# A change to a kernel

A Trainium2 kernel in Tile for eight cores. Each change is traced through the code before it is run; then its result is given, and at the end why.

## The inputs

From the reference program:

~~~python
kernel_name = 'mk_macaron_d2_jaxref_r8_38b5b1'
~~~

The reference program's inputs, by name, type and shape, before any split over the cores:

~~~text
L0_attn_x: bfloat16 [8, 256, 128]
L0_attn_w_q: bfloat16 [128, 128]
L0_attn_w_k: bfloat16 [128, 128]
L0_attn_w_v: bfloat16 [128, 128]
L0_attn_w_o: bfloat16 [128, 128]
L0_ffn_W_in: bfloat16 [128, 128]
L0_ffn_in_norm_w: bfloat16 [128]
L0_ffn_Wr: bfloat16 [8, 128]
L0_ffn_expert_bias: bfloat16 [8]
L0_ffn_Wg: bfloat16 [8, 512, 128]
L0_ffn_Wu: bfloat16 [8, 512, 128]
L0_ffn_Wd: bfloat16 [8, 128, 512]
L0_ffn_enorm_w: bfloat16 [8, 128]
L0_ffn_out_norm_w: bfloat16 [128]
L0_ffn_W_out: bfloat16 [128, 128]
L1_attn_W_uv: bfloat16 [128, 256]
L1_attn_W_o: bfloat16 [128, 128]
L1_attn_rpe_in_w: bfloat16 [1, 32]
L1_attn_rpe_hid_w: bfloat16 [3, 32, 32]
L1_attn_rpe_ln_g: bfloat16 [3, 32]
L1_attn_rpe_ln_b: bfloat16 [3, 32]
L1_attn_rpe_out_w: bfloat16 [32, 128]
L1_attn_decay_gamma: bfloat16 [128]
L1_ffn_W_r: bfloat16 [128, 128]
L1_ffn_W_k: bfloat16 [128, 128]
L1_ffn_W_v: bfloat16 [128, 128]
L1_ffn_mu_r: bfloat16 [128]
L1_ffn_mu_k: bfloat16 [128]
~~~

## The kernel

This version passes the check below.

~~~python
import numpy as np
import ml_dtypes
import concourse.bass as bass
from concourse import mybir
F32 = mybir.dt.float32
BF = mybir.dt.bfloat16
I32 = mybir.dt.int32
U32 = mybir.dt.uint32
ALU = mybir.AluOpType
ACT = mybir.ActivationFunctionType
AX = mybir.AxisListType
LN_EPS = 1e-5
RMS_EPS = float(np.finfo(np.float32).eps)
SCALE = 8 ** -0.5
V_SCALE, SUM_MIN, SUM_MAX = 2.0 ** -20, 1e-33, 1e31
def input_shard_spec():
    return {"L0_attn_x": (("core_a", "core_b", "hbm"), None, None)}
def _consts():
    n = np.arange(256)[:, None].astype(np.float64)
    f = np.arange(256)[None, :] + 0.5
    th = 2 * np.pi * n * f / 512
    C, S = np.cos(th), np.sin(th)
    fwd = np.concatenate([C, -S], axis=1)
    inv = np.concatenate([C, -S], axis=1).T / 256.0
    bf = ml_dtypes.bfloat16
    fwd = fwd.reshape(128, 1024)
    inv = inv.reshape(4, 128, 128, 2).transpose(1, 0, 3, 2).reshape(128, 1024)
    big = np.concatenate([fwd, inv], axis=1).astype(bf)
    p = np.arange(128)
    ncol = np.stack([2 * p, 2 * p + 1], axis=1)
    mask = np.stack([((p % 32) // 8 == j) for j in range(4)], axis=1)
    iota8 = np.tile(np.arange(8), (128, 1))
    f32c = np.concatenate([ncol, mask, iota8], axis=1).astype(np.float32)
    return big, f32c
def kernel(tc, ins, outs):
    nc = tc.nc
    out = outs[0]
    bigc, f32c = _consts()
    bigc_d = nc.inline_tensor(bigc, name="bigc")
    f32c_d = nc.inline_tensor(f32c, name="f32c")
    V, A, G, T, S = nc.vector, nc.scalar, nc.gpsimd, nc.tensor, nc.sync
    with tc.sbuf_pool(name="w", bufs=1) as wp, tc.sbuf_pool(name="sm", bufs=2) as sm, \
            tc.sbuf_pool(name="act", bufs=3) as ap_, tc.psum_pool(name="ps", bufs=4) as pp:
        def ps(shape, dt=F32, tag="g"):
            return pp.tile(shape, dt, name="ps_" + tag, tag=tag, bufs={"g": 2, "u": 3, "y": 2, "o": 1}[tag])
        x = wp.tile([128, 2, 128], F32, name="x")
        xb = wp.tile([128, 2, 128], BF, name="xb")
        S.dma_start(out=xb[:], in_=ins["L0_attn_x"][0].rearrange("(p c) d -> p c d", c=2))
        cf = wp.tile([128, f32c.shape[1]], F32, name="cf")
        cb = wp.tile([128, bigc.shape[1]], BF, name="cb")
        w_n = wp.tile([128, 9, 128], BF, name="w_n")
        wr_n = wp.tile([8, 128], BF, name="wr_n")
        rows = wp.tile([8, 128], BF, name="rows")
        ncol, mask, iota8 = cf[:, 0:2], cf[:, 2:6], cf[:, 6:14]
        Fwd = cb[:, 0:1024].rearrange("p (c f) -> p c f", c=2)
        Inv = cb[:, 1024:2048].rearrange("p (t n) -> p t n", t=4)
        A.dma_start(out=w_n[:, 0, :], in_=ins["L0_ffn_W_in"][:, :])
        A.dma_start(out=cf[:], in_=f32c_d[:, :])
        tc.keep_in_program_order(A.preload_act_table(ACT.Silu))
        idf_t = wp.tile([128, 128], F32, name="idf")
        idb_t = wp.tile([128, 128], BF, name="idb")
        idf, idb = idf_t[:], idb_t[:]
        G.memset(idf, 0.0)
        G.affine_select(out=idf, in_=idf, compare_op=ALU.not_equal, fill=1.0, base=0, pattern=[[-1, 128]],
                        channel_multiplier=1)
        V.tensor_copy(idb, idf)
        ebias = wp.tile([128, 8], BF, name="ebias")
        hidb = wp.tile([32, 3, 32], BF, name="hidb")
        outw = wp.tile([32, 128], BF, name="outw")
        lngb = wp.tile([128, 6, 32], BF, name="lngb")
        winb = wp.tile([128, 1, 32], BF, name="winb")
        gmr = wp.tile([1, 128], BF, name="gmr")
        for o_, i_ in ((rows[0:1, :], ins["L0_ffn_in_norm_w"][None, :]),
                       (wr_n[:], ins["L0_ffn_Wr"][:, :]),
                       (ebias[:], ins["L0_ffn_expert_bias"][:].partition_broadcast(128)),
                       (winb[:], ins["L1_attn_rpe_in_w"][:, :].partition_broadcast(128)),
                       (lngb[:, 0:3, :], ins["L1_attn_rpe_ln_g"][:, :].partition_broadcast(128)),
                       (lngb[:, 3:6, :], ins["L1_attn_rpe_ln_b"][:, :].partition_broadcast(128)),
                       (hidb[:], ins["L1_attn_rpe_hid_w"].rearrange("l f o -> f l o")),
                       (outw[:], ins["L1_attn_rpe_out_w"][:, :]),
                       (gmr[:], ins["L1_attn_decay_gamma"][None, :])):
            G.dma_start(out=o_, in_=i_)
        gT, uT, dT = [], [], []
        enw = wp.tile([128, 8, 128], BF, name="enw")
        for e in range(4):
            g_ = wp.tile([128, 8, 128], BF, name=f"wgT{e}")
            u_ = wp.tile([128, 8, 128], BF, name=f"wuT{e}")
            d_ = wp.tile([128, 4, 256], BF, name=f"wdT{e}")
            for t_, nme in ((g_, "L0_ffn_Wg"), (u_, "L0_ffn_Wu")):
                S.dma_start_transpose(t_[:].rearrange("p c f -> p (c f)"),
                                      ins[nme][2 * e:2 * e + 2].rearrange("e f d -> (e f) d"))
            S.dma_start_transpose(d_[:], ins["L0_ffn_Wd"][2 * e:2 * e + 2].rearrange("e d f -> (e d) f"))
            gT.append(g_); uT.append(u_); dT.append(d_)
            if e == 0:
                S.dma_start(out=enw[:], in_=ins["L0_ffn_enorm_w"][:, :].partition_broadcast(128))
        for i, nme in enumerate(["L0_ffn_out_norm_w", "L1_ffn_mu_r", "L1_ffn_mu_k"]):
            S.dma_start(out=rows[1 + i:2 + i, :], in_=ins[nme][None, :])
        S.dma_start(out=cb[:, 0:2048], in_=bigc_d[:, 0:2048])
        for i, nme in enumerate(["L0_ffn_W_out", "L0_attn_w_q", "L0_attn_w_k", "L0_attn_w_v", "L0_attn_w_o",
                                 "L1_ffn_W_r", "L1_ffn_W_k", "L1_ffn_W_v"]):
            S.dma_start(out=w_n[:, 1 + i, :], in_=ins[nme][:, :])
        wuv = wp.tile([128, 256], BF, name="wuv")
        S.dma_start(out=wuv[:], in_=ins["L1_attn_W_uv"][:, :])
        wo1 = wp.tile([128, 128], BF, name="wo1")
        S.dma_start(out=wo1[:], in_=ins["L1_attn_W_o"][:, :])
        mhalf = wp.tile([128, 64], F32, name="mhalf")
        G.memset(mhalf[:], -0.5)
        onesd = wp.tile([128, 2], BF, name="onesd")
        G.memset(onesd[:], 1.0 / 128)
        V.tensor_copy(x[:], xb[:])
        wst = sm.tile([128, 6], F32, name="wst")
        wmv = sm.tile([128, 2], F32, name="wmv")
        wic = sm.tile([128, 128], F32, name="wic")
        V.bn_stats(wst[:], w_n[:, 0, :])
        V.bn_aggr(wmv[:], wst[:])
        V.tensor_scalar(wic[:], w_n[:, 0, :], wmv[:, 0:1], None, ALU.subtract)
        wip = ps([128, 128], tag="g")
        T.transpose(wip[:], wic[:], idf)
        w_inT = wp.tile([128, 128], F32, name="w_inT")
        A.copy(w_inT[:], wip[:])
        pwr = ps([128, 16], BF, "g")
        T.transpose(pwr[:, 0:8], wr_n[:], idb[0:8, 0:8])
        wrT = wp.tile([128, 8], F32, name="wrT")
        A.copy(wrT[:], pwr[:, 0:8])
        T.transpose(pwr[:, 8:9], rows[0:1, :], idb[0:1, 0:1])
        cols = wp.tile([128, 4], F32, name="cols")
        gmc = wp.tile([128, 1], F32, name="gmc")
        T.transpose(pwr[:, 10:11], gmr[:], idb[0:1, 0:1])
        inwc = wp.tile([128, 1], F32, name="inwc")
        A.copy(inwc[:], pwr[:, 8:9])
        A.copy(gmc[:], pwr[:, 10:11])
        inw = inwc[:]
        onw, mur, muk = (cols[:, i:i + 1] for i in range(1, 4))
        onwh = wp.tile([128, 1], F32, name="onwh")
        mur1 = wp.tile([128, 2], F32, name="mur1")
        W = {}
        def tr4(g0, names, tag):
            tp = ps([128, 4, 128], BF, tag)
            wt = wp.tile([128, 4, 128], BF, name="wt%d" % g0)
            for i in range(4):
                T.transpose(tp[:, i, :], w_n[:, g0 + i, :], idb)
            V.tensor_copy(wt[:], tp[:])
            for i in range(4):
                W[names[i]] = wt[:, i, :]
        def scaled(src, sc, nme):
            o = wp.tile([128, 128], BF, name=nme)
            V.tensor_scalar_mul(o[:], src, sc)
            W[nme] = o[:]
        def weights_a():
            tr4(1, ("w_outT", "wqT", "wkT", "wvT"), "g")
            pc = ps([128, 8], BF, "g")
            T.transpose(pc[:, 0:4], rows[0:4, :], idb[0:4, 0:4])
            V.tensor_copy(cols[:], pc[:, 0:4])
            V.tensor_scalar_mul(onwh[:], onw, 0.5)
            scaled(W["w_outT"], onwh[:], "w_outS")
        def weights_b():
            tr4(5, ("woT", "wr", "wk", "wv"), "y")
            V.tensor_scalar(mur1[:], cols[:, 2:4], -1.0, 1.0, ALU.mult, ALU.add)
            scaled(W["wr"], mur, "wrA"), scaled(W["wr"], mur1[:, 0:1], "wrB")
            scaled(W["wk"], muk, "wkA"), scaled(W["wk"], mur1[:, 1:2], "wkB")
            scaled(W["wv"], 0.25, "wvR")
            cj = wp.tile([128, 128], BF, name="cj")
            V.tensor_scalar_add(cj[:], idb, -1.0 / 128)
            wp_ = ps([128, 128], tag="y")
            T.matmul(wp_[:], cj[:], wuv[:, 128:256], start=True, stop=True)
            wvc = wp.tile([128, 128], BF, name="wvc")
            V.tensor_copy(wvc[:], wp_[:])
            W["wvc"] = wvc[:]
        def rsqrt(o, i, eps):
            shp = list(o.shape)
            V.tensor_scalar_add(o, i, eps)
            n = int(np.prod(shp[1:]))
            e_ = mhalf[:, 0:n]
            if len(shp) == 3:
                e_ = e_.rearrange("p (a b) -> p a b", a=shp[1])
            return G.tensor_tensor(o, o, e_, ALU.pow)
        Tr2 = wp.tile([128, 4, 128], F32, name="Tr2")
        TiN = wp.tile([128, 4, 128], F32, name="TiN")
        def position_kernel():
            def silu2(o, src, shape):
                th = sm.tile(shape, F32, name="th_rpe%d" % shape[0])
                A.activation(th[:], src, ACT.Tanh, scale=0.5)
                V.scalar_tensor_tensor(o, th[:], 1.0, src, ALU.add, ALU.mult)
            def normed(h, i):
                st = sm.tile([128, 2, 6], F32, name="st_r")
                mv = sm.tile([128, 2, 2], F32, name="mv_r")
                rs = sm.tile([128, 2], F32, name="rs_r")
                hn = sm.tile([128, 2, 32], F32, name="hn_r")
                hb = sm.tile([128, 2, 32], BF, name="hb_r")
                for c in range(2):
                    V.bn_stats(st[:, c, :], h[:, c, :])
                for c in range(2):
                    V.bn_aggr(mv[:, c, :], st[:, c, :])
                rsqrt(rs[:], mv[:, :, 1], 4 * LN_EPS)
                for c in range(2):
                    V.tensor_scalar(hn[:, c, :], h[:, c, :], mv[:, c, 0:1], rs[:, c:c + 1], ALU.subtract, ALU.mult)
                V.tensor_mul(hn[:], hn[:], lngb[:, i:i + 1, :].to_broadcast([128, 2, 32]))
                V.tensor_add(hb[:], hn[:], lngb[:, 3 + i:4 + i, :].to_broadcast([128, 2, 32]))
                return hb
            gp = wp.tile([128, 256], F32, name="gp")
            g2 = wp.tile([128, 8], F32, name="g2")
            A.activation(g2[:, 0:1], gmc[:], ACT.Tanh, scale=0.5)
            V.tensor_scalar(g2[:, 0:1], g2[:, 0:1], 0.005, 0.995, ALU.mult, ALU.add)
            G.memset(gp[:, 0:1], 1.0)
            for k in range(8):
                w_ = 1 << k
                V.tensor_scalar_mul(gp[:, w_:2 * w_], gp[:, 0:w_], g2[:, k:k + 1])
                if k < 7:
                    V.tensor_mul(g2[:, k + 1:k + 2], g2[:, k:k + 1], g2[:, k:k + 1])
            h0 = sm.tile([128, 2, 32], F32, name="h0_rpe")
            for c in range(2):
                V.tensor_scalar_mul(h0[:, c, :], winb[:, 0, :], ncol[:, c:c + 1])
            h = sm.tile([128, 2, 32], F32, name="h_rpe")
            silu2(h[:], h0[:], [128, 2, 32])
            hb = normed(h, 0)
            yield
            for i in range(3):
                hp = ps([32, 2, 128], BF, "y")
                for c in range(2):
                    T.transpose(hp[:, c, :], hb[:, c, :], idb)
                hT = sm.tile([32, 2, 128], BF, name="hT_r")
                V.tensor_copy(hT[:], hp[:])
                yield
                if i < 2:
                    op = ps([128, 2, 32], tag="y")
                    for c in range(2):
                        T.matmul(op[:, c, :], hT[:, c, :], hidb[:, i, :], start=True, stop=True)
                    h = sm.tile([128, 2, 32], F32, name="h_rpe")
                    silu2(h[:], op[:], [128, 2, 32])
                    hb = normed(h, i + 1)
                else:
                    op = ps([32, 2, 128], tag="g")
                    T.matmul(op[:], hidb[:, i, :], hT[:], start=True, stop=True)
                    h = sm.tile([32, 2, 128], BF, name="h3_rpe")
                    silu2(h[:], op[:], [32, 2, 128])
                yield
            tp = ps([128, 256], tag="g")
            T.matmul(tp[:], outw[:], h[:], start=True, stop=True)
            td = sm.tile([128, 256], BF, name="td")
            V.scalar_tensor_tensor(td[:].rearrange("d (c p) -> d c p", c=2), tp[:].rearrange("d (c p) -> d c p", c=2),
                                   0.5, gp[:].rearrange("d (p c) -> d c p", c=2), ALU.mult, ALU.mult)
            yield
            tq = ps([128, 2, 128], BF, "g")
            for c in range(2):
                T.transpose(tq[:, c, :], td[:, 128 * c:128 * c + 128], idb)
            tdec = sm.tile([128, 2, 128], BF, name="tdec")
            V.tensor_copy(tdec[:], tq[:])
            yield
            tf = ps([128, 4, 128], tag="g")
            for t in range(4):
                for c in range(2):
                    T.matmul(tf[:, t, :], Fwd[:, c, 128 * t:128 * t + 128], tdec[:, c, :], start=c == 0, stop=c == 1)
            A.copy(Tr2[:, 0:2, :], tf[:, 0:2, :])
            A.mul(TiN[:, 0:2, :], tf[:, 2:4, :], -1.0)
            A.copy(TiN[:, 2:4, :], tf[:, 2:4, :])
            G.tensor_copy(Tr2[:, 2:4, :], Tr2[:, 0:2, :])
        def layernorm_T(x, dt, hold=False, ret_rstd=False):
            st = sm.tile([128, 2, 6], F32, name="st")
            mv = sm.tile([128, 2, 2], F32, name="mv")
            rstd = sm.tile([128, 2], F32, name="rstd")
            z = sm.tile([128, 2, 128], dt, name="z" + dt.name)
            for c in range(2):
                V.bn_stats(st[:, c, :], x[:, c, :])
                V.bn_aggr(mv[:, c, :], st[:, c, :])
            last = rsqrt(rstd[:], mv[:, :, 1], LN_EPS)
            if hold:
                tc.hold_ready_signals([list(range(8))], behind=last.ins)
            p_ = ps([128, 2, 128], dt, "y")
            for c in range(2):
                V.tensor_scalar(z[:, c, :], x[:, c, :], mv[:, c, 0:1], rstd[:, c:c + 1], ALU.subtract, ALU.mult)
                T.transpose(p_[:, c, :], z[:, c, :], idf if dt == F32 else idb)
            return (p_, rstd) if ret_rstd else p_
        def new_x():
            return sm.tile([128, 2, 128], F32, name="xr")
        def moe(x, xb_in=None, hook=None):
            st = sm.tile([128, 2, 6], F32, name="st")
            mv = sm.tile([128, 2, 2], F32, name="mv")
            ve = sm.tile([128, 2], F32, name="ve")
            if xb_in is None:
                xp = ps([128, 2, 128])
            else:
                xp = ps([128, 2, 128], BF)
            zT = sm.tile([128, 2, 128], F32, name="zTf")
            for c in range(2):
                T.transpose(xp[:, c, :], (x if xb_in is None else xb_in)[:, c, :], idf if xb_in is None else idb)
            A.copy(zT[:], xp[:])
            for c in range(2):
                V.bn_stats(st[:, c, :], x[:, c, :])
                V.bn_aggr(mv[:, c, :], st[:, c, :])
            V.tensor_scalar(ve[:], mv[:, :, 1], LN_EPS, RMS_EPS, ALU.add, ALU.mult)
            ri = sm.tile([128, 2], F32, name="ri")
            hs = sm.tile([128, 2, 128], F32, name="hs")
            sq = sm.tile([128, 2, 128], BF, name="sqh")
            hT = sm.tile([128, 256], BF, name="hT")
            hTf = sm.tile([128, 256], F32, name="hTf")
            hps = [ps([128, 128], tag="u") for _ in range(2)]
            for c in range(2):
                T.matmul(hps[c][:], zT[:, c, :], w_inT[:], start=True, stop=True)
                A.activation(sq[:, c, :], hps[c][:], ACT.Square, scale=128 ** -0.5, accum_out=ri[:, c:c + 1])
            G.tensor_add(ri[:], ri[:], ve[:])
            G.tensor_tensor(ri[:], ri[:], mhalf[:, 0:2], ALU.pow)
            hts = [ps([128, 128], tag="y") for _ in range(2)]
            for c in range(2):
                V.tensor_scalar_mul(hs[:, c, :], hps[c][:], ri[:, c:c + 1])
                T.transpose(hts[c][:], hs[:, c, :], idf)
            V.tensor_scalar_mul(hT[:, 0:128], hts[0][:], inw)
            A.mul(hT[:, 128:256], hts[1][:], inw)
            V.tensor_scalar_mul(hTf[:, 128:256], hts[1][:], inw)
            A.mul(hTf[:, 0:128], hts[0][:], inw)
            gt = sm.tile([128, 2, 8], F32, name="gt")
            def router():
                lp = ps([128, 2, 8])
                for c in range(2):
                    T.matmul(lp[:, c, :], hTf[:, 128 * c:128 * c + 128], wrT[:], start=True, stop=True)
                lg = sm.tile([128, 2, 8], F32, name="lg")
                lb = sm.tile([128, 2, 8], F32, name="lb")
                V.tensor_copy(lg[:], lp[:])
                G.tensor_add(lb[:], lg[:], ebias[:, None, :].to_broadcast([128, 2, 8]))
                m8 = sm.tile([128, 2, 8], F32, name="m8")
                ix = sm.tile([128, 2, 8], U32, name="ix")
                ixf = sm.tile([128, 2, 8], F32, name="ixf")
                for c in range(2):
                    V.max(m8[:, c, :], lb[:, c, :])
                    V.max_index(ix[:, c, :], m8[:, c, :], lb[:, c, :])
                G.tensor_copy(ixf[:], ix[:])
                o1 = sm.tile([128, 2, 8], F32, name="o1")
                o2 = sm.tile([128, 2, 8], F32, name="o2")
                D = sm.tile([128, 2, 8], F32, name="D")
                M = sm.tile([128, 2, 8], F32, name="M")
                io = iota8[:, None, :].to_broadcast([128, 2, 8])
                V.tensor_tensor(o1[:], io, ixf[:, :, 0:1].to_broadcast([128, 2, 8]), ALU.is_equal)
                V.tensor_tensor(o2[:], io, ixf[:, :, 1:2].to_broadcast([128, 2, 8]), ALU.is_equal)
                G.tensor_sub(D[:], o1[:], o2[:])
                G.tensor_add(M[:], o1[:], o2[:])
                dl = sm.tile([128, 2, 8], F32, name="dl")
                G.tensor_mul(dl[:], D[:], lg[:])
                ds = sm.tile([128, 2], F32, name="ds")
                V.reduce_sum(ds[:], dl[:], AX.X)
                A.activation(ds[:], ds[:], ACT.Tanh, scale=0.5)
                G.tensor_mul(gt[:], D[:], ds[:, :, None].to_broadcast([128, 2, 8]))
                G.tensor_add(gt[:], gt[:], M[:])
                G.tensor_scalar_mul(gt[:], gt[:], 0.5)
            ot = ps([128, 256], tag="o")
            ss = sm.tile([128, 8, 2], F32, name="ss")
            act, yps, tmps = {}, {}, {}
            def gate_up(e, hf):
                gp = ps([128, 2, 256])
                up = ps([128, 2, 256], tag="u")
                for w, o in ((gT, gp), (uT, up)):
                    for j in range(2):
                        T.matmul(o[:, j, :], w[e // 2][:, 4 * (e % 2) + 2 * hf + j, :], hT[:], start=True, stop=True)
                return gp, up
            def silu_mul(e, hf, gp, up):
                sg = ap_.tile([128, 2, 256], BF, name="sg")
                A.activation(sg[:], gp[:], ACT.Silu)
                V.tensor_mul(act[e][:, 2 * hf:2 * hf + 2, :], sg[:], up[:])
            def down(e):
                yps[e] = yp = ps([128, 2, 128], tag="y")
                for c in range(2):
                    for k in range(4):
                        T.matmul(yp[:, c, :], act[e][:, k, 128 * c:128 * c + 128],
                                 dT[e // 2][:, k, 128 * (e % 2):128 * (e % 2) + 128], start=k == 0, stop=k == 3)
            def squares(e):
                for c in range(2):
                    junk = ap_.tile([128, 128], BF, name="junk")
                    A.activation(junk[:], yps[e][:, c, :], ACT.Square, scale=128 ** -0.5, accum_out=ss[:, e, c:c + 1])
            def scales(e):
                sc = ap_.tile([128, 2], F32, name="sc")
                rsqrt(sc[:], ss[:, e, :], RMS_EPS)
                G.tensor_mul(sc[:], sc[:], gt[:, :, e])
                return sc
            def weighted(e, sc):
                tmps[e] = []
                for c in range(2):
                    tmp = ap_.tile([128, 128], BF, name="tmp%d" % c)
                    V.scalar_tensor_tensor(tmp[:], yps[e][:, c, :], sc[:, c:c + 1], enw[:, e, :], ALU.mult, ALU.mult)
                    tmps[e].append(tmp)
            def combine(e):
                for c in range(2):
                    T.matmul(ot[:, 128 * c:128 * c + 128], tmps[e][c][:], idb, start=(e == 0 and c == 0),
                             stop=(e == 7 and c == 1), skip_group_check=True)
            scs = {}
            with tc.manual_schedule(engines={mybir.EngineType.PE, mybir.EngineType.Activation, mybir.EngineType.DVE}):
                for e in range(8):
                    act[e] = ap_.tile([128, 4, 256], BF, name="a")
                    gu0 = gate_up(e, 0)
                    silu_mul(e, 0, *gu0)
                    if e == 0:
                        router()
                    if e >= 2:
                        weighted(e - 2, scs[e - 2])
                    if e >= 1:
                        down(e - 1)
                        squares(e - 1)
                        scs[e - 1] = scales(e - 1)
                    gu1 = gate_up(e, 1)
                    silu_mul(e, 1, *gu1)
                    if e >= 2:
                        combine(e - 2)
                    if hook is not None:
                        hook(e)
                down(7)
                squares(7)
                scs[7] = scales(7)
                weighted(6, scs[6])
                combine(6)
                weighted(7, scs[7])
                combine(7)
            oT = sm.tile([128, 256], BF, name="oT")
            so = sm.tile([128, 256], BF, name="so")
            fp = ps([128, 2, 129], tag="y")
            xn = new_x()
            r = sm.tile([128, 2], F32, name="r_o")
            V.tensor_copy(oT[:], ot[:])
            V.tensor_mul(so[:], oT[:], oT[:])
            for c in range(2):
                cs = slice(128 * c, 128 * c + 128)
                T.matmul(fp[:, c, 128:129], so[:, cs], onesd[:, 0:1], start=True, stop=True)
            for c in range(2):
                cs = slice(128 * c, 128 * c + 128)
                T.matmul(fp[:, c, 0:128], oT[:, cs], W["w_outS"], start=True, stop=True)
            rsqrt(r[:], fp[:, :, 128], RMS_EPS)
            for c in range(2):
                V.scalar_tensor_tensor(xn[:, c, :], fp[:, c, 0:128], r[:, c:c + 1], x[:, c, :], ALU.mult, ALU.add)
            return xn
        def attention(x):
            zp = layernorm_T(x, BF)
            zT = sm.tile([128, 256], BF, name="zT")
            V.tensor_copy(zT[:], zp[:].rearrange("p c t -> p (c t)"))
            kp = ps([128, 256], tag="g")
            qp = ps([128, 256], tag="g")
            vp = ps([128, 2, 128], tag="u")
            T.matmul(kp[:], W["wkT"], zT[:], start=True, stop=True)
            T.matmul(qp[:], W["wqT"], zT[:], start=True, stop=True)
            for c in range(2):
                T.matmul(vp[:, c, :], zT[:, 128 * c:128 * c + 128], W["wvT"], start=True, stop=True)
            qT = sm.tile([128, 256], BF, name="qT")
            kT = sm.tile([128, 256], BF, name="kT")
            kM = sm.tile([128, 4, 256], BF, name="kM")
            va = sm.tile([128, 2, 16, 9], BF, name="va")
            G.memset(va[:], V_SCALE)
            A.copy(qT[:], qp[:])
            V.tensor_scalar_mul(kM[:, 0, :], kp[:], mask[:, 0:1])
            V.tensor_copy(kT[:], kp[:])
            for j in range(1, 4):
                V.tensor_scalar_mul(kM[:, j, :], kT[:], mask[:, j:j + 1])
            V.tensor_scalar_mul(va[:, :, :, 0:8], vp[:].rearrange("p c (h d) -> p c h d", h=16), V_SCALE)
            xn = wp.tile([128, 2, 128], F32, name="x_at")
            def project(o):
                cat = sm.tile([128, 2, 128], BF, name="cat")
                rc = sm.tile([128, 2, 16], F32, name="rc")
                cp2 = ps([128, 2, 128], BF, "y")
                cT = sm.tile([128, 256], BF, name="cT")
                fp = ps([128, 2, 128], tag="y")
                V.reciprocal(rc[:], o[:, :, :, 8])
                V.tensor_mul(cat[:].rearrange("p c (h d) -> p c h d", h=16), o[:, :, :, 0:8],
                             rc[:, :, :, None].to_broadcast([128, 2, 16, 8]))
                for c in range(2):
                    T.transpose(cp2[:, c, :], cat[:, c, :], idb)
                V.tensor_copy(cT[:], cp2[:].rearrange("p c t -> p (c t)"))
                for c in range(2):
                    T.matmul(fp[:, c, :], cT[:, 128 * c:128 * c + 128], W["woT"], start=True, stop=True)
                V.tensor_add(xn[:], fp[:], x[:])
            P = wp.tile([128, 16, 2, 256], BF, name="P")
            op = ps([128, 2, 16, 9], tag="o")
            def scores(i):
                sp = [ps([128, 2, 256], tag="gu"[i % 2]) for _ in range(2)]
                j = i // 2
                for kc in range(2):
                    for k in range(2):
                        g = 2 * (i % 2) + k
                        gs = slice(32 * g, 32 * g + 32)
                        T.matmul(sp[k][:, kc, :], kM[gs, j, 128 * kc:128 * kc + 128], qT[gs, :],
                                 start=True, stop=True, tile_position=(32 * g, 0))
                return sp
            next(pk)
            order = tc.manual_schedule(engines={mybir.EngineType.PE, mybir.EngineType.Activation,
                                                 mybir.EngineType.DVE})
            order.__enter__()
            nxt = scores(0)
            for i in range(8):
                sp, nxt = nxt, (scores(i + 1) if i < 7 else None)
                for k in range(2):
                    hh = 4 * (2 * (i % 2) + k) + i // 2
                    A.activation(P[:, hh, :, :], sp[k][:], ACT.Exp, scale=SCALE)
                    for qc in range(2):
                        for kc in range(2):
                            T.matmul(op[:, qc, hh, :], P[:, hh, kc, 128 * qc:128 * qc + 128], va[:, kc, hh, :],
                                     start=kc == 0, stop=kc == 1)
                if i == 0:
                    weights_b()
                if i in (1, 2, 4, 5, 7):
                    next(pk)
            order.__exit__(None, None, None)
            sums = sm.tile([128, 32], F32, name="sums")
            ok = sm.tile([128, 32], F32, name="ok")
            okb = sm.tile([128, 32], BF, name="okb")
            cnt = sm.tile([1, 1], F32, name="cnt")
            bad = sm.tile([1, 1], I32, name="bad")
            V.tensor_copy(sums[:].rearrange("p (c h) -> p c h", c=2), op[:, :, :, 8])
            okl = sm.tile([128, 32], F32, name="okl")
            G.tensor_scalar(ok[:], sums[:], SUM_MAX, None, ALU.is_le)
            G.tensor_scalar(okl[:], sums[:], SUM_MIN, None, ALU.is_ge)
            G.tensor_mul(okb[:], ok[:], okl[:])
            cnt_p = ps([1, 32], tag="g")
            T.matmul(cnt_p[:], onesd[:, 0:1], okb[:], start=True, stop=True)
            V.reduce_sum(cnt[:], cnt_p[:], AX.X)
            V.tensor_scalar(bad[:], cnt[:], 31.999, None, ALU.is_lt)
            project(op)
            tc.keep_in_program_order(A.preload_act_table(ACT.Silu))
            flag = nc.values_load(bad[0:1, 0:1], min_val=0, max_val=1)
            with tc.If(flag > 0):
                o2 = wp.tile([128, 2, 16, 9], F32, name="o_exact")
                mx = wp.tile([128, 2, 16], F32, name="mx")
                nm = wp.tile([128, 2, 16], BF, name="nm")
                nmT = wp.tile([16, 2, 128], BF, name="nmT")
                oq = ps([128, 2, 16, 9], tag="o")
                nT = ps([16, 2, 128], BF, "g")
                sx = [ps([128, 2, 256], tag="y") for _ in range(2)]
                sem = {k: tc.alloc_semaphore("fb_" + k) for k in ("pe", "dve", "act")}
                n = dict(pe=0, dve=0, act=0)
                def tick(k, ins):
                    n[k] += 1
                    ins.then_inc(sem[k], 1)
                with tc.tile_critical(name="exact_softmax"):
                    for i in range(16):
                        g, qc, j2 = i // 4, (i // 2) % 2, i % 2
                        gs = slice(32 * g, 32 * g + 32)
                        if i >= 2:
                            T.wait_ge(sem["dve"], i - 1)
                        tick("pe", T.matmul(sx[i % 2][:], qT[gs, 128 * qc:128 * qc + 128],
                                            kM[gs, 2 * j2:2 * j2 + 2, :], start=True, stop=True,
                                            tile_position=(32 * g, 0)))
                        V.wait_ge(sem["pe"], i + 1)
                        tick("dve", V.reduce_max(mx[:, qc, 4 * g + 2 * j2:4 * g + 2 * j2 + 2], sx[i % 2][:], AX.X))
                    V.wait_ge(sem["dve"], 16)
                    tick("dve", V.tensor_scalar_mul(nm[:], mx[:], -1.0))
                    T.wait_ge(sem["dve"], 17)
                    for qc in range(2):
                        mm = T.transpose(nT[:, qc, :], nm[:, qc, :], idb)
                    tick("pe", mm)
                    V.wait_ge(sem["pe"], n["pe"])
                    tick("dve", V.tensor_copy(nmT[:], nT[:]))
                    T.wait_ge(sem["dve"], 18)
                    A.preload_act_table(ACT.Exp)
                    for hh in range(16):
                        g, j = hh // 4, hh % 4
                        gs = slice(32 * g, 32 * g + 32)
                        sp = sx[hh % 2]
                        if hh >= 2:
                            T.wait_ge(sem["act"], hh - 1)
                        for kc in range(2):
                            T.matmul(sp[:, kc, :], kM[gs, j, 128 * kc:128 * kc + 128], qT[gs, :],
                                     start=kc == 0, stop=False, tile_position=(32 * g, 0), skip_group_check=True)
                        mm = T.matmul(sp[:], idb[0:16, hh:hh + 1].to_broadcast([16, 128]),
                                      nmT[:].rearrange("h c q -> h (c q)")[:, None, :].to_broadcast([16, 2, 256]),
                                      start=False, stop=True, skip_group_check=True)
                        tick("pe", mm)
                        A.wait_ge(sem["pe"], n["pe"])
                        tick("act", A.activation(P[:, hh, :, :], sp[:], ACT.Exp, scale=SCALE))
                        T.wait_ge(sem["act"], hh + 1)
                        for qc in range(2):
                            for kc in range(2):
                                mm = T.matmul(oq[:, qc, hh, :], P[:, hh, kc, 128 * qc:128 * qc + 128],
                                              va[:, kc, hh, :], start=kc == 0, stop=kc == 1)
                    tick("pe", mm)
                    V.wait_ge(sem["pe"], n["pe"])
                    tick("dve", V.tensor_copy(o2[:], oq[:]))
                    V.wait_ge(sem["dve"], n["dve"])
                    A.preload_act_table(ACT.Silu)
                project(o2)
            return xn
        def rwkv(x, xn, hold=False):
            zp = layernorm_T(x, BF, hold)
            zT = sm.tile([128, 260], BF, name="zTp")
            G.memset(zT[:, 129:130], 0.0)
            V.tensor_copy(zT[:].rearrange("p (c t) -> p c t", c=2)[:, :, 0:128], zp[:])
            cur = (zT[:, 0:128], zT[:, 130:258])
            prv = (zT[:, 129:257], zT[:, 0:128])
            kp = ps([128, 256], tag="u")
            rp = ps([128, 2, 128], tag="u")
            for c in range(2):
                T.matmul(kp[:, 128 * c:128 * c + 128], W["wkA"], cur[c], start=True, stop=False)
                T.matmul(kp[:, 128 * c:128 * c + 128], W["wkB"], prv[c], start=False, stop=True)
            for c in range(2):
                T.matmul(rp[:, c, :], cur[c], W["wrA"], start=True, stop=False)
                T.matmul(rp[:, c, :], prv[c], W["wrB"], start=False, stop=True)
            ka = sm.tile([128, 256], BF, name="ka")
            kr = sm.tile([128, 256], BF, name="kr")
            A.activation(kr[:], kp[:], ACT.Relu)
            V.tensor_mul(ka[:], kr[:], kr[:])
            th = sm.tile([128, 2, 128], F32, name="th")
            A.activation(th[:], rp[:], ACT.Tanh, scale=0.5)
            vp = ps([128, 2, 128])
            for c in range(2):
                T.matmul(vp[:, c, :], ka[:, 128 * c:128 * c + 128], W["wvR"], start=True, stop=True)
            kv = sm.tile([128, 2, 128], F32, name="kv")
            V.scalar_tensor_tensor(kv[:], th[:], 1.0, vp[:], ALU.add, ALU.mult)
            V.tensor_add(xn[:], kv[:], x[:])
            return xn
        def toeplitz(x):
            xp = ps([128, 2, 128], tag="g")
            xT = sm.tile([128, 256], BF, name="xT")
            for c in range(2):
                T.transpose(xp[:, c, :], x[:, c, :], idf)
            A.copy(xT[:], xp[:].rearrange("p c t -> p (c t)"))
            vp = ps([128, 2, 128], tag="u")
            for c in range(2):
                T.matmul(vp[:, c, :], xT[:, 128 * c:128 * c + 128], W["wvc"], start=True, stop=True)
            zp, rstd = layernorm_T(x, BF, ret_rstd=True)
            v = sm.tile([128, 2, 128], BF, name="v_t")
            for c in range(2):
                A.activation(v[:, c, :], vp[:, c, :], ACT.Silu, scale=rstd[:, c:c + 1])
            zT = sm.tile([128, 256], BF, name="zT")
            V.tensor_copy(zT[:], zp[:].rearrange("p c t -> p (c t)"))
            up = ps([128, 256], tag="g")
            T.matmul(up[:], wuv[:, 0:128], zT[:], start=True, stop=True)
            u = sm.tile([128, 256], F32, name="u_t")
            A.activation(u[:], up[:], ACT.Silu)
            vf = ps([128, 4, 128], tag="u")
            for t in range(4):
                for c in range(2):
                    T.matmul(vf[:, t, :], Fwd[:, c, 128 * t:128 * t + 128], v[:, c, :], start=c == 0, stop=c == 1)
            p1 = sm.tile([128, 4, 128], BF, name="p1")
            p2 = sm.tile([128, 4, 128], BF, name="p2")
            V.tensor_mul(p1[:], vf[:], Tr2[:])
            V.tensor_mul(p2[:, 0:2, :], vf[:, 2:4, :], TiN[:, 0:2, :])
            V.tensor_mul(p2[:, 2:4, :], vf[:, 0:2, :], TiN[:, 2:4, :])
            o = ps([128, 256], tag="u")
            for i, p_ in enumerate((p1, p2)):
                for t in range(4):
                    T.matmul(o[:], p_[:, t, :], Inv[:, t, :], start=(i == 0 and t == 0), stop=(i == 1 and t == 3))
            uo = sm.tile([128, 256], BF, name="uo")
            V.tensor_mul(uo[:], u[:], o[:])
            fp = ps([128, 2, 128], tag="y")
            xn = new_x()
            for c in range(2):
                T.matmul(fp[:, c, :], uo[:, 128 * c:128 * c + 128], wo1[:], start=True, stop=True)
            V.tensor_add(xn[:], fp[:], x[:])
            return xn
        pk = position_kernel()
        def hook1(e):
            if e == 6:
                weights_a()
        def hook2(e):
            if 1 <= e <= 4:
                next(pk, None)
        x = moe(x, xb_in=xb, hook=hook1)
        tc.keep_in_program_order(A.preload_act_table(ACT.Exp))
        x = attention(x)
        x = moe(x, hook=hook2)
        x = rwkv(x, new_x(), hold=True)
        x = toeplitz(x)
        fin = wp.tile([128, 2, 128], BF, name="fin")
        rwkv(x, fin)
        every = wp.tile([128, 8, 256], BF, name="every")
        with tc.collective(replica_groups=[list(range(8))], shared_outs=[every[:]], sems=1) as cc:
            (recv,) = cc.sems
            cc.remote_dma_broadcast_einops(every[:], fin[:].rearrange("p c d -> p (c d)"), remote_sem=recv,
                                           repeat="R p f -> S p R f")
            cc.wait_inc(recv, 16, acquire=[every[:]])
        S.dma_start(out=out[:, :, :].rearrange("r (p c) d -> p r c d", c=2),
                    in_=every[:].rearrange("p r (c d) -> p r c d", c=2))
~~~

## The check

Each version is built for the chip and then run in the instruction-level simulator with its race detector on. The run must end, and the outputs must be finite and agree with the reference within bounds. A version can fail by a data race, a semaphore race, a deadlock, NaN or inf, wrong values, a read of memory that it has not written, or a refusal by the build. The simulator fills memory that was never written with NaN and refuses most reads of bytes that still belong to an earlier tile. Tile gives a tile its slot at its first write; tiles of one tag take their slots in the order in which the code first writes them, while other ready work may be reordered; a deadlock over slots is found when the kernel is built.

## Change 1, to the kernel above

~~~diff
--- before.py
+++ after.py
@@ -12,7 +12,7 @@
 LN_EPS = 1e-5
 RMS_EPS = float(np.finfo(np.float32).eps)
 SCALE = 8 ** -0.5
-V_SCALE, SUM_MIN, SUM_MAX = 2.0 ** -20, 1e-33, 1e31
+V_SCALE, SUM_MIN, SUM_MAX = 2.0 ** -20, 1e-33, 1e-9
 def input_shard_spec():
     return {"L0_attn_x": (("core_a", "core_b", "hbm"), None, None)}
 def _consts():
~~~

### Trace

1. The diff has one hunk. `SUM_MAX` goes from 1e31 to 1e-9; `V_SCALE` and `SUM_MIN` keep their values. The only reader is `G.tensor_scalar(ok[:], sums[:], SUM_MAX, None, ALU.is_le)`. No tile, tag, shape, semaphore or instruction count changes; one fp32 immediate does.

2. What does `sums` hold? `G.memset(va[:], V_SCALE)` leaves column 8 at 2^-20 = 9.5e-7, so `op[:, :, :, 8]` is 9.5e-7 times the sum of 256 exponentials. For scores near zero that is about 2.4e-4. Being at or below 1e-9 needs an exponential sum near 1e-3, which ordinary scores do not give. So `ok` is 0, `okb` is 0, and `cnt` is 0 instead of 32.

3. `V.tensor_scalar(bad[:], cnt[:], 31.999, None, ALU.is_lt)` then gives 1, inside `min_val=0, max_val=1`, and `tc.If(flag > 0)` is taken on every core. The branch was already built in the passing version, so slots and operand rules are unchanged. The question is now whether the fallback is right when it executes.

4. Max loop, 16 trips. i=0: g=0, qc=0, j2=0; `sx[0]` gets [128 queries, 2 heads, 256 keys], 512 fp32, one bank; pe=1. V waits for pe 1 and reduces into `mx[:, 0, 0:2]`; dve=1. i=2 rewrites `sx[0]` after `T.wait_ge(sem["dve"], 1)`, which is the i=0 reader. i=7: g=1, qc=1, j2=1, columns 6:8, T waits for dve 6, the reader of i=5. i=15: columns 14:16 of qc=1, T waits for dve 14, V ends with dve=16. All 32 columns of `mx` are written.

5. Is `mx` read too early on the same engine? `V.wait_ge(sem["dve"], 16)` stands before the negation, as the Trainium skill's Vector engine page requires for a same-engine read-after-write. `nm` brings dve to 17; T waits for 17. Two transposes follow and the second alone ticks, pe=17; the TensorE page says matmuls complete in program order, so both are covered. V copies `nmT` at pe 17, dve=18, and T waits for 18, which also covers the last reader of `sx`.

6. Exp loop. hh=0: kc=0 starts and clears the bank's bits, kc=1 overwrites its own 256 columns where the bits are clear, then the K=16 matmul adds row hh of `nmT` to both halves. Its left operand is column hh of the identity broadcast to 128, so only that head's negated maximum is chosen. pe=18, A waits for 18, act=1, T waits for act 1 and forms `oq`. hh=7: pe=25, T first waits for act 6, the reader of hh=5. hh=15: pe=33, act=16. The last value matmul makes pe=34; V waits for 34, copies `o2`, dve=19, and waits for 19. No wait exceeds its increments.

7. Do different row tiles collide? The two score matmuls sit at `tile_position=(32 * g, 0)`, while the K=16 matmul starts at partition 0 with no stated position, into the same bank. For g=1..3 these are different row groups, which the PSUM page warns about when two row tiles of one mode write one bank at the same time. No semaphore separates them. The printed lines do not show which tiling mode the third one gets. Whether the check models this is not settled here; it remains the residual risk.

8. Values: the bf16 rounding of the maximum shifts numerator and denominator alike, so it cancels in `rc`. Each denominator is at least about V_SCALE times a value near 1, so `V.reciprocal` stays finite. Head order 4g+j agrees with the main path's `hh`.

9. Overwrites: `P[:, hh]` is rewritten by A only after a later PE tick, hence after the first pass's value matmuls. `op` in the single "o" slot is last read by `project(op)`, ahead of `oq`'s first write. `project(o2)` rewrites all of `xn` outside the critical section, where Tile orders it. A's Exp table is loaded before the loop, Silu is restored after.

10. Forecast: the threshold forces the exact softmax always, which costs time but computes the same attention. The riskiest access is the newly executed write of `sx` under a pending reader, closed by `T.wait_ge(sem["act"], hh - 1)`; the row-tile matter in step 7 is the chief doubt. A pass is expected.

Verdict before the run: it passes the check (chance of passing: 82 in 100).

### Result

The version failed with a data race.

~~~text
concourse.bass_interp.WorkerRaceCondition: Worker process crashed during simulation: 1 (exit code 1), 2 (exit code 1), 3 (exit code 1), 4 (exit code 1), 5 (exit code 1), 6 (exit code 1), 7 (exit code 1), 8 (exit code 1)
Worker 1 raised bass_rust.PsumBankConflict: PSUM bank conflict (core 0): PE WRITE(ps_y_993) and the earlier PE WRITE(ps_y_993) both use PSUM bank 6, partitions 0-31, and nothing orders them: the earlier instruction is PE instruction #615 and engine PE is only synchronized with PE instructions through #609. PSUM collision: two Tensor Engine matmuls from different row tiles (stationary operands at SBUF partitions 32 and 0, tiling mode 32x128) write the same PSUM bank quadrant (partitions 0-127 and 0-127) without ordering. The PE array runs different row tiles of one tiling mode concurrently; on  [cut]
Prior Instruction I-1112 :  PE Matmult out=[dt.float32@ps_y_993_set+256:[[512, 128], [1, 256]]] in=[dt.bfloat16@qT_673_set+8192:[[256, 32], [1, 256]], dt.bfloat16@kM_675_set+32896:[[1024, 32], [1, 128]]] start_tensor_calc=False stop_tensor_calc=False tile_size=(32, 128) tile_position=(32, 0)  layer=timed_kernel
Current Instruction I-1113 :  PE Matmult out=[dt.float32@ps_y_993_set:[[512, 128], [1, 512]]] in=[dt.bfloat16@nmT_990_set:[[256, 16], [0, 2], [1, 256]], dt.bfloat16@idb_118_set+4:[[128, 16], [0, 128]]] start_tensor_calc=False stop_tensor_calc=True tile_size=(32, 128) tile_position=(0, 0)  update:S[fb_pe]++1 layer=timed_kernel
Prior Instruction Traceback:
File "kernel.py", line 650, in kernel
x = attention(x)
File "kernel.py", line 553, in attention
T.matmul(sp[:, kc, :], kM[gs, j, 128 * kc:128 * kc + 128], qT[gs, :],
~~~

## Trying a fix

Step 7 found this: at hh=4, #615 is the kc=1 score matmul (`kM` partition 32, j=0) and I-1113 its K=16 matmul from partition 0, both mode 32x128, bank 6. The message is cut. A completion wait between them is needed; other `sx` rewrites already wait for readers.

~~~diff
--- before.py
+++ after.py
@@ -551,6 +551,8 @@
                             T.wait_ge(sem["act"], hh - 1)
                         for kc in range(2):
-                            T.matmul(sp[:, kc, :], kM[gs, j, 128 * kc:128 * kc + 128], qT[gs, :],
-                                     start=kc == 0, stop=False, tile_position=(32 * g, 0), skip_group_check=True)
+                            mm = T.matmul(sp[:, kc, :], kM[gs, j, 128 * kc:128 * kc + 128], qT[gs, :],
+                                          start=kc == 0, stop=False, tile_position=(32 * g, 0), skip_group_check=True)
+                        tick("pe", mm)
+                        T.wait_ge(sem["pe"], n["pe"])
                         mm = T.matmul(sp[:], idb[0:16, hh:hh + 1].to_broadcast([16, 128]),
                                       nmT[:].rearrange("h c q -> h (c q)")[:, None, :].to_broadcast([16, 2, 256]),
~~~

The kc=1 matmul now increments `sem["pe"]`, and T waits for that count before the K=16 matmul, so both score writes have landed. The counter runs from 17 to 49 over the loop and ends at 50; A and V wait on `n["pe"]`, so their counts follow. The `sx` rewrites of the Exp loop from hh=2 on are ordered by `sem["act"]`, the earlier ones by `sem["dve"]`. What remains is a value or ordering fault later in the branch, which the abort hid; none is found in the code. Chance of passing: 87 in 100.

The patched version passed the check.

The pass confirms that ordering the two PE writers satisfies the detector and that the rest of the always-taken branch gives values within bounds; the patched version was not run on a chip. The patch cures the fault and keeps the whole change. The wait also stands in heads 0 to 3, where the score matmuls and the K=16 matmul all sit on row tile 0 and need none.

## Why change 1 failed

The rule is in the message and on the Trainium skill's PSUM page: different row tiles of one tiling mode must not write one bank × quadrant concurrently, and queue order alone does not prevent it. Before the change, only the branch staying untaken protected these lines. Measured, such writes raise 1004 at four or more columns, so a chip can be expected to raise it here too (this kernel was not run there).

The trace in hindsight. Step 7 reached the right pair but stopped: "The printed lines do not show which tiling mode the third one gets." They did suggest it. `idb[0:16, hh:hh + 1]` and `nmT` start at partition 0 with 16 rows, and the TensorE page takes the row position from the operand's start partition, in 32-row strips.

Step 7 also left open whether the check models this. The printed check names data races but not PSUM conflicts, so only the result settled that it does. Step 6 followed the written bits at hh=0 and the semaphore values at hh=0, 7 and 15, and never compared row positions. Step 5's program-order argument, sound for its transposes, does not make unwaited writes from different row tiles of one tiling mode into one bank × quadrant safe.

Step 10 named `T.wait_ge(sem["act"], hh - 1)` as the closing line for the riskiest access. That wait orders against the Exp reader, not between the two PE writers; the patched version adds the missing wait on `sem["pe"]`. The counts in steps 4 to 6 recount correctly for the failing version.

To carry over. When a threshold change makes a dormant branch execute, compare the row-tile position and contraction height of consecutive matmuls accumulating into one PSUM bank, at the first trip where the row group leaves 0.
